# A change to a kernel

A Trainium2 kernel in raw Bass. Each change is traced through the code before it is run; then its result is given, and at the end why.

## The inputs

From the reference program:

~~~python
kernel_name = 'mk_xattn_seq_d1_seqx_r2_3ba68d'
~~~

The reference program's inputs, by name, type and shape:

~~~text
x: float32 [2, 2048, 512]
ctx_1024: float32 [2, 154, 512]
mask_BxS2_ik0: int32 [2, 154]
L0_xattn_ln0_w: float32 [512]
L0_xattn_ln0_b: float32 [512]
L0_xattn_qkv_w: float32 [1536, 512]
L0_xattn_sa_proj_w: float32 [512, 512]
L0_xattn_ln1_w: float32 [512]
L0_xattn_ln1_b: float32 [512]
L0_xattn_q_w: float32 [512, 512]
L0_xattn_k_w: float32 [512, 512]
L0_xattn_v_w: float32 [512, 512]
L0_xattn_ca_proj_w: float32 [512, 512]
L0_xattn_ln2_w: float32 [512]
L0_xattn_ln2_b: float32 [512]
L0_xattn_fc1_w: float32 [2048, 512]
L0_xattn_fc1_b: float32 [2048]
L0_xattn_fc2_w: float32 [512, 2048]
L0_xattn_fc2_b: float32 [512]
~~~

## The kernel

This version passes the check below. Parts that the changes do not touch are left out, as marked.

~~~python
import math
from contextlib import ExitStack
import concourse.bass as bass
from concourse import mybir
P = 128
ALU = mybir.AluOpType
ACT = mybir.ActivationFunctionType
F32 = mybir.dt.float32
F32R = mybir.dt.float32r
I32 = mybir.dt.int32
AX_X = mybir.AxisListType.X
HEAD_DIM = 32
HEADS_PER_GROUP = P // HEAD_DIM
TOK = 512
SUB = TOK // P
EPS = 1e-5
MASK_BIAS = -10000.0
class Memory:
# ... lines 19 to 23 left out
        self.nc.all_engine_barrier()
    def sbuf(self, name, shape, dtype=F32):
        return self.stack.enter_context(self.nc.sbuf_tensor(f"{self.phase}_{name}", shape, dtype))
    def psum(self, name, shape):
        return self.stack.enter_context(self.nc.psum_tensor(f"{self.phase}_{name}", shape, F32))
    def sem(self, name):
        self.sems.append(self.nc.alloc_semaphore(f"{self.phase}_{name}"))
        return self.sems[-1]
def wait_alone(eng, sem, value, passed):
    eng.wait_ge(sem, value)
    eng.sem_inc(passed, 1)
def product(nc, out, left, right, first, last):
    (left_high, left_low), (right_high, right_low) = left, right
    nc.tensor.matmul(out, left_high, right_high, start=first, stop=False)
    nc.tensor.matmul(out, left_high, right_low, start=False, stop=False)
    return nc.tensor.matmul(out, left_low, right_high, start=False, stop=last)
def make_identity(nc, pool, identity, ident_done):
    nc.gpsimd.memset(identity[:], 0.0).then_inc(ident_done, 1)
    pool.wait_ge(ident_done, 1)
    nc.gpsimd.affine_select(out=identity[:], in_=identity[:], compare_op=ALU.not_equal, fill=1.0, base=0,
                            pattern=[[-1, P]], channel_multiplier=1).then_inc(ident_done, 1)
def token_phase(nc, name, x_in, ln_w, ln_b, attn=None, proj_w=None, x_out=None, v_w=None, v_out=None,
                qk=(), xn_out=None):
    dim = x_in.shape[1]
    tiles = x_in.shape[0] // TOK
    chunks = dim // P
    out_groups = dim // P
    n_v = SUB if v_w is not None else 0
    n_qk = len(qk) * out_groups
    n_out = n_v + n_qk
    n_early = n_out - out_groups if n_out > out_groups else n_out // 2
    slots = 4
    weights = ([proj_w] if proj_w is not None else []) + ([v_w] if v_w is not None else []) + [w for w, _ in qk]
    i_proj = 0
    i_v = 1 if proj_w is not None else 0
    i_qk = i_v + (1 if v_w is not None else 0)
    with ExitStack() as stack:
        m = Memory(nc, stack, name)
        w_raw = m.sbuf("w_raw", [P, 2, chunks, dim])
        w_high = m.sbuf("w_high", [P, len(weights), chunks, dim], F32R) if weights else None
        w_low = m.sbuf("w_low", [P, len(weights), chunks, dim], F32R) if weights else None
        gain = m.sbuf("gain", [P, chunks])
        shift = m.sbuf("shift", [P, chunks])
        identity = m.sbuf("identity", [P, P])
        x = m.sbuf("x", [P, 2, SUB, dim])
        stats = m.sbuf("stats", [P, SUB, 6])
        moments = m.sbuf("moments", [P, SUB, 2])
        var = m.sbuf("var", [P, SUB])
        rstd = m.sbuf("rstd", [P, SUB])
        minus_half = m.sbuf("minus_half", [P, SUB])
        xn = m.sbuf("xn", [P, 2, SUB, dim])
        xt = m.sbuf("xt", [P, chunks, TOK])
        xt_high = m.sbuf("xt_high", [P, 2, chunks, TOK], F32R)
        xt_low = m.sbuf("xt_low", [P, 2, chunks, TOK], F32R)
        if attn is not None:
            a_raw = m.sbuf("a_raw", [P, 2, chunks, TOK])
            a_high = m.sbuf("a_high", [P, 2, chunks, TOK], F32R)
            a_low = m.sbuf("a_low", [P, 2, chunks, TOK], F32R)
        if n_qk:
            r_high = m.sbuf("r_high", [P, slots, TOK], F32R)
# ... lines 84 to 91 stand in the diff
        ln_loaded = m.sem("ln_loaded")
        ident_done = m.sem("ident_done")
        waits_passed = m.sem("waits_passed")
        x_loaded = [m.sem(f"x_loaded{u}") for u in range(2)]
        a_loaded = [m.sem(f"a_loaded{u}") for u in range(2)]
        a_high_done = m.sem("a_high_done")
        a_ready = m.sem("a_ready")
        x_stored = [m.sem(f"x_stored{u}") for u in range(2)]
        proj_done = m.sem("proj_done")
        x_ready = m.sem("x_ready")
        stats_done = m.sem("stats_done")
        moments_done = m.sem("moments_done")
        var_done = m.sem("var_done")
        rstd_done = m.sem("rstd_done")
        xn_ready = m.sem("xn_ready")
        turn_done = m.sem("turn_done")
        xt_done = m.sem("xt_done")
        xt_high_done = m.sem("xt_high_done")
        xt_ready = m.sem("xt_ready")
        xt_stored = [m.sem(f"xt_stored{u}") for u in range(2)]
        result_done = m.sem("result_done")
        high_done = m.sem("high_done")
        result_read = m.sem("result_read")
        stored = [m.sem(f"stored{k}") for k in range(slots)]
        v_stored = [m.sem(f"v_stored{s}") for s in range(SUB)]
        x_view = x_in.rearrange("(t s p) d -> t p s d", p=P, s=SUB)
        with nc.Block() as block:
            @block.sync
            def _(sp):
                def load_attn(t, u):
                    sp.dma_start(a_raw[:, u], attn.rearrange("(c p) t -> p c t", p=P)[:, :, bass.ds(t * TOK, TOK)]
                                 ).then_inc(a_loaded[u], 16)
                def load_x(t, u):
                    sp.dma_start(x[:, u], x_view[t]).then_inc(x_loaded[u], 16)
                if attn is not None:
                    load_attn(0, 0)
                load_x(0, 0)
                sp.dma_start(gain[:], ln_w).then_inc(ln_loaded, 16)
                sp.dma_start(shift[:], ln_b).then_inc(ln_loaded, 16)
                for k, w in enumerate(weights):
                    if k >= 2:
                        sp.wait_ge(w_ready, k - 1)
                    sp.dma_start(w_raw[:, k % 2], w.rearrange("(c p) n -> p c n", p=P)).then_inc(w_loaded[k % 2], 16)
                if attn is not None:
                    load_attn(1, 1)
                load_x(1, 1)
                def store_results(t, u, items):
                    for n in items:
                        wait_alone(sp, result_read, t * n_out + n + 1, waits_passed)
                        if n < n_v:
                            sp.dma_start(v_out[bass.ds(t * TOK + n * P, P), :], v_sb[:, n]).then_inc(v_stored[n], 16)
                        else:
                            k = n - n_v
                            to, group = qk[k // out_groups][1], k % out_groups
# ... lines 146 to 155 stand in the diff
                            x_stored[u], 16)
                    if xn_out is not None:
                        wait_alone(sp, xt_ready, chunks * (t + 1), waits_passed)
                        for part, src in ((0, xt_high), (1, xt_low)):
                            sp.dma_start(xn_out[part].rearrange("(c p) t -> p c t", p=P)[:, :, bass.ds(t * TOK, TOK)],
                                         src[:, u].bitcast(F32)).then_inc(xt_stored[u], 16)
                    if reload:
                        wait_alone(sp, xn_ready, SUB * (t + 1), waits_passed)
# ... lines 164 to 175 stand in the diff
                    if xn_out is not None:
                        sp.wait_ge(xt_stored[u], 32 * tiles // 2)
                for k in range(slots if n_qk else 0):
                    sp.wait_ge(stored[k], 32 * tiles * (n_qk // slots))
                for s in range(n_v):
                    sp.wait_ge(v_stored[s], 16 * tiles)
            @block.gpsimd
            def _(pool):
                make_identity(nc, pool, identity, ident_done)
                nc.gpsimd.memset(minus_half[:], -0.5).then_inc(ident_done, 1)
                pool.wait_ge(ident_done, 3)
                def inverse_root(t):
                    pool.wait_ge(var_done, 2 * (t + 1))
                    nc.gpsimd.tensor_tensor(rstd[:], var[:], minus_half[:], ALU.pow).then_inc(rstd_done, 1)
                with pool.Fori(0, tiles) as t:
                    inverse_root(t)
            @block.tensor
            def _(pe):
                def w_parts(k, c, cols):
# ... lines 195 to 257 stand in the diff
                    for c in range(chunks):
# ... lines 259 to 269 stand in the diff
                        if n < n_v:
                            continue
# ... lines 272 to 278 stand in the diff
                        act.wait_ge(proj_done, SUB * (t - 1))
                    nc.scalar.activation(a_high[:, u], a_raw[:, u], ACT.Copy).then_inc(a_high_done, 1)
                if attn is not None:
                    high_attn(0, 0)
                for k in range(len(weights)):
                    act.wait_ge(w_loaded[k % 2], 16 * (k // 2 + 1))
# ... lines 285 to 295 stand in the diff
                split_turned(0, 0)
                body(0, 0, True, True)
                body(1, 1, True, True)
                with act.Fori(1, tiles // 2 - 1) as pair:
                    body(2 * pair, 0, True, True)
                    body(2 * pair + 1, 1, True, True)
                body(tiles - 2, 0, True, False)
                body(tiles - 1, 1, False, False)
            @block.vector
            def _(dve):
                def norm(t, u):
                    dve.wait_ge(x_loaded[u], 16 * (t // 2 + 1))
# ... lines 308 to 314 stand in the diff
                        if proj_w is not None:
                            dve.wait_ge(x_ready, SUB * t + s + 1)
                        return nc.vector.bn_stats(stats[:, s], x[:, u, s]).then_inc(stats_done, 1)
                    def moments_of(s):
                        nc.vector.bn_aggr(moments[:, s], stats[:, s]).then_inc(moments_done, 1)
                    def var_of(a, b):
                        dve.wait_ge(moments_done, SUB * t + b)
                        nc.vector.tensor_scalar(var[:, a:b], moments[:, a:b, 1], EPS, None, ALU.add).then_inc(var_done, 1)
                    half = SUB // 2
                    for s in range(half):
                        stats_of(s)
                    dve.wait_ge(stats_done, SUB * t + half)
                    for s in range(half, SUB):
                        stats_of(s)
                    for s in range(half):
                        moments_of(s)
                    dve.wait_ge(stats_done, SUB * (t + 1))
                    var_of(0, half)
                    for s in range(half, SUB):
                        moments_of(s)
                    var_of(half, SUB)
                    dve.wait_ge(rstd_done, t + 1)
                    for s in range(SUB):
                        nc.vector.tensor_scalar(xn[:, u, s], x[:, u, s], moments[:, s, 0:1], rstd[:, s:s + 1],
                                                ALU.subtract, ALU.mult).then_inc(xn_ready, 1)
                def low_turned(t, u):
                    for c in range(chunks):
                        dve.wait_ge(xt_high_done, chunks * t + c + 1)
                        nc.vector.tensor_tensor(xt_low[:, u, c], xt[:, c], xt_high[:, u, c].bitcast(F32),
                                                ALU.subtract).then_inc(xt_ready, 1)
                def low_parts(t, items):
                    for n in items:
# ... lines 347 to 370 stand in the diff
                for k in range(len(weights)):
                    dve.wait_ge(w_high_done, k + 1)
                    nc.vector.tensor_tensor(w_low[:, k], w_raw[:, k % 2], w_high[:, k].bitcast(F32),
                                            ALU.subtract).then_inc(w_ready, 1)
                    if k == 0:
                        norm(0, 0)
                if attn is not None:
                    low_attn(1, 1)
                low_turned(0, 0)
                body(0, 0, True, True)
                body(1, 1, True, True)
                with dve.Fori(1, tiles // 2 - 1) as pair:
                    body(2 * pair, 0, True, True)
                    body(2 * pair + 1, 1, True, True)
                body(tiles - 2, 0, True, False)
                body(tiles - 1, 1, False, False)
def order_of_work(steps, heads, n_parts, products, sums, n_sums, first_steps, item_cost):
    group_cost = 4.3
    exp_cost = 2.2
    bank_turn = 4.6
    pool_cost = 20.8
    signal = 1.2
    products, sums = list(products), list(sums)
    order = []
    clock = 0.0
    second = first = 0
    second_end = [-9.0, -9.0]
    item_read = [-9.0, -9.0]
    exp_end = []
    exp_free, pool_free = 0.0, 22.0
    sum_ready = {}
    while second < steps * heads or first < n_parts or products or sums:
        behind = first < n_parts * (second / heads / first_steps + 0.02)
        choices = []
        if second < steps * heads and first >= min(n_parts, n_parts * (second / heads / first_steps - 0.04)):
            if second // heads - 4 not in [n + of * steps for _, (_, n, of) in products]:
                choices.append((second_end[-2] + bank_turn, 0, "second"))
        if first < n_parts and behind:
            choices.append((item_read[-2] + signal if first % 2 == 0 else 0.0, 1, "first"))
        if products:
            step, (_, n, of) = products[0]
            if second >= step * heads and (of == -1 or len(exp_end) >= heads * (n + 1)):
                late = second >= (step - 1) * heads + 6
                choices.append((exp_end[heads * (n + 1) - 1] + signal if of == 0 else 0.0, 0.5 if late else 2, "product"))
        if sums:
            step, (_, n, of) = sums[0]
            if second >= step * heads and of == -1:
                choices.append(((22.0 if n == n_sums - 1 else 4.0) + signal, 2.5, "sum"))
            elif second >= step * heads and n in sum_ready:
                choices.append((sum_ready[n] + signal, 2.5, "sum"))
        if not choices:
            choices = [(0.0, 0, "first" if first < n_parts else "product" if products else "sum")]
        ready = [choice for choice in choices if choice[0] <= clock]
        start, _, what = min(ready, key=lambda choice: choice[1]) if ready else min(choices)
        clock = max(clock, start)
        if what == "second":
            order.append(("second", second, 0))
            clock += 1
            second_end.append(clock)
            exp_free = max(exp_free + 0.2, clock + 0.9) + exp_cost
# ... lines 431 to 441 left out
        else:
            order.append((products if what == "product" else sums).pop(0)[1])
            clock += group_cost
    return order
def attention_phase(nc, name, q_t, k_t, v, out, keys, tiles_per_stage, mask_rows=None):
# ... lines 447 to 457 left out
    masked = mask_rows is not None
# ... lines 459 to 478 left out
    n_turned = n_max if n_max <= 32 else P
# ... lines 480 to 534 left out
    for job, n in position.items():
# ... lines 536 to 545 left out
        for j, tiles in enumerate(sets):
            if what == "second" and number == heads * (steps - n_k + tiles[-1]) + heads - 1:
                traffic.append((n, "k", j, of))
            if what == "weigh" and number == steps - n_k + tiles[-1]:
# ... lines 550 to 552 left out
    with ExitStack() as stack:
# ... lines 554 to 558 left out
        v_sb = m.sbuf("v_sb", [P, n_k, P])
# ... lines 560 to 564 left out
        row_max = m.sbuf("row_max", [P, n_turned])
# ... lines 566 to 571 left out
        first = m.psum("first", [P, 2, item_banks * TOK])
        second = m.psum("second", [P, 2, TOK])
        weighted = m.psum("weighted", [P, n_acc, TOK])
        total = m.psum("total", [P, n_acc, TOK])
# ... lines 576 to 586 left out
        turned = m.sem("turned")
# ... lines 588 to 598 left out
        waits_passed = m.sem("waits_passed")
        def ge(eng, sem, value, alone=False):
            if isinstance(value, int) and value <= 0:
                return
            if alone and not isinstance(value, int):
                wait_alone(eng, sem, value, waits_passed)
# ... lines 605 to 608 left out
        with nc.Block() as block:
            @block.sync
            def _(sp):
                def stacked(dst, src, parts, rows, cols, sem):
                    for j, part in enumerate(parts):
                        sp.dma_start(dst[j * HEAD_DIM:(j + 1) * HEAD_DIM].bitcast(F32),
                                     src[part, rows, cols].rearrange("(a d) t -> d a t", d=HEAD_DIM)).then_inc(sem, 16)
# ... lines 616 to 635 left out
                def load_v(g, j):
                    b, group = group_of(g)
                    k0, n = sets[j][0], len(sets[j])
                    sp.dma_start(v_sb[0:width, k0:k0 + n],
# ... lines 640 to 644 left out
                def load_q_hold(i, h):
                    group, cols = query_slice(i)
                    a, n = head_sets[h][0], len(head_sets[h])
                    stacked(q_hold[:, a:a + n], q_t, (0, 1, 0), bass.ds(group * P + a * HEAD_DIM, n * HEAD_DIM), cols,
                            q_hold_loaded[h])
                def load_q_move(i):
                    group, cols = query_slice(i)
                    stacked(q_move[:, i % 2], q_t, (0, 1, 0), bass.ds(group * P, P), cols, q_move_loaded)
# ... lines 653 to 657 left out
                def store_out(i, r):
                    n = i * r_tiles + r
                    ge(sp, mean_done, n + 1, alone=True)
                    group, cols = query_slice(i, r, TOK)
                    sp.dma_start(out[bass.ds(group * P, P), cols], mean[:, r % n_acc]).then_inc(out_stored[r % n_acc], 16)
                def stage(i, g, qt):
                    first_one = isinstance(i, int) and i == 0
                    last = isinstance(i, int) and i == stages - 1
                    last2 = isinstance(i, int) and i >= stages - 2
                    new_next = (qt + 1) % stages_per_group == 0 and not last
                    new_after = (qt + 2) % stages_per_group == 0 and not last2
                    after = (i + 2) // stages_per_group if isinstance(i, int) or stages_per_group == 1 else g + 1
# ... lines 670 to 709 left out
                with sp.Fori(peel, groups - 2) as g:
# ... lines 711 to 721 left out
            def _(pool):
# ... lines 723 to 726 left out
                def add_pairs(i):
                    for p in range(n_sums):
# ... lines 729 to 731 left out
                        nc.gpsimd.tensor_tensor(pair_sum[0:width, p % 2], expo[0:width, t % p_slots],
                                                expo[0:width, (t + 1) % p_slots], ALU.add).then_inc(pair_done, 1)
                add_pairs(0)
                with pool.Fori(1, stages) as i:
                    add_pairs(i)
            @block.tensor
            def _(pe):
                def first_pass(i, part):
# ... lines 740 to 747 left out
                    if long:
                        mm = nc.tensor.matmul(first[:, n % 2, half * TOK:(half + 1) * TOK],
# ... lines 750 to 752 left out
                    else:
                        mm = nc.tensor.matmul(first[:, n % 2, half * keys:(half + 1) * keys],
                                              q_hold[0:score_rows, a, (s + half) * P:(s + half + 1) * P],
                                              k_move[0:score_rows, a], start=True, stop=True)
                    if half == 1:
                        mm.then_inc(first_done, 1)
                def turn_max(i):
                    ge(pe, row_max_done, i + 1)
                    nc.tensor.transpose(first[0:n_turned, 0, 0:P], row_max[:], identity[:]).then_inc(turned, 1)
                def second_pass(i, n):
                    t, a = n // heads, n % heads
                    r, k = t // n_k, t % n_k
                    if a == 0 and r == 0:
                        for j, tiles in enumerate(sets):
                            if k == tiles[0]:
# ... lines 768 to 775 left out
                def weigh(i, t):
                    r, k = t // n_k, t % n_k
                    if r == 0:
                        for j, tiles in enumerate(sets):
                            if k == tiles[0]:
# ... lines 781 to 784 left out
                    for a in range(heads):
                        cols = slice(a * HEAD_DIM, (a + 1) * HEAD_DIM)
                        mm = nc.tensor.matmul(weighted[cols, r % n_acc], v_sb[0:width, k, cols],
                                              expo[0:width, t % p_slots, a], start=k == 0, stop=k == n_k - 1)
                    mm.then_inc(weighted_done, 1)
                def add_up(i, p):
# ... lines 791 to 794 left out
                    for a in range(heads):
                        cols = slice(a * HEAD_DIM, (a + 1) * HEAD_DIM)
                        mm = nc.tensor.matmul(total[cols, r % n_acc], ones[0:width], pair_sum[0:width, p % 2, a],
                                              start=k == 0, stop=k == sums_per_tile - 1)
                    mm.then_inc(total_done, 1)
# ... lines 800 to 819 left out
                with pe.Fori(1, stages - 1) as i:
# ... lines 821 to 828 left out
            def _(act):
# ... lines 830 to 838 left out
                def take_weighted(i, r):
# ... lines 840 to 842 left out
                    nc.scalar.activation(unscaled[:], weighted[:, r % n_acc], ACT.Copy).then_inc(weighted_read, 1)
                def take_total(i, r):
# ... lines 845 to 847 left out
                    nc.scalar.activation(sums[:], total[:, r % n_acc], ACT.Copy).then_inc(sums_read, 1)
# ... lines 849 to 859 left out
                with act.Fori(1, stages) as i:
# ... lines 861 to 863 left out
            def _(dve):
# ... lines 865 to 871 left out
                def maxima(i, n):
# ... lines 873 to 880 left out
                    else:
                        if n == 0:
                            ge(dve, turned, i)
# ... lines 884 to 887 left out
                def split_max(i):
                    if long:
                        ge(dve, first_read, n_reads * i + n_items)
                        ge(dve, turned, i)
                        nc.vector.tensor_reduce(row_max[:, 0:n_max], part_max[:], AX_X, ALU.max).then_inc(row_max_done, 1)
                    ge(dve, max_loaded, 32 * i)
                    ge(dve, turned, i + 1)
# ... lines 895 to 898 left out
                def divide(i, r, part):
                    n = i * r_tiles + r
                    if part < 2:
                        ge(dve, sums_read, n + 1)
                        ge(dve, mean_done, n)
                        cols = slice(part * (TOK // 2), (part + 1) * (TOK // 2))
                        nc.vector.reciprocal(inverse[:, cols], sums[:, cols]).then_inc(inverse_done, 1)
# ... lines 906 to 930 left out
                with dve.Fori(1, stages - 1) as i:
# ... lines 932 to 937 left out
def context_phase(nc, ctx_t, mask, k_w, v_w, k_t, v, mask_rows):
    dim, keys = ctx_t.shape
    batches, batch_keys = mask.shape
    chunks = dim // P
# ... lines 942 to 944 left out
    with ExitStack() as stack:
# ... lines 946 to 954 left out
        v_sb = m.sbuf("v_sb", [P, pieces, dim])
        mask_raw = m.sbuf("mask_raw", [batches, batch_keys], I32)
        bias = m.sbuf("bias", [batches, batch_keys])
        bias_high = m.sbuf("bias_high", [batches, batch_keys], F32R)
        bias_low = m.sbuf("bias_low", [batches, batch_keys], F32R)
        result = m.psum("result", [P, 4 + pieces, TOK])
# ... lines 961 to 963 left out
        high_done = m.sem("high_done")
# ... lines 965 to 970 left out
        with nc.Block() as block:
            @block.sync
            def _(sp):
# ... lines 974 to 984 left out
                for n in range(pieces):
                    sp.wait_ge(result_ready, chunks + n + 1)
                    sp.dma_start(v[n * piece:(n + 1) * piece, :], v_sb[0:piece, n]).then_inc(stored, 16)
                sp.wait_ge(stored, 16 * (2 + 2 * chunks + pieces))
            @block.scalar
            def _(act):
                act.wait_ge(c_loaded, 16)
                nc.scalar.activation(c_high[:], c_raw[:], ACT.Copy).then_inc(high_done, 1)
                for k in range(2):
                    act.wait_ge(w_loaded[k], 16)
                    nc.scalar.activation(w_high[:, k], raw[:, k], ACT.Copy).then_inc(high_done, 1)
                for g in range(chunks):
                    act.wait_ge(product_done, g + 1)
                    nc.scalar.activation(k_high[:, g], result[:, g, 0:keys], ACT.Copy).then_inc(k_high_done, 1)
            @block.vector
            def _(dve):
                dve.wait_ge(high_done, 1)
                nc.vector.tensor_tensor(c_low[:], c_raw[:], c_high[:].bitcast(F32), ALU.subtract).then_inc(split_done, 1)
                for k in range(2):
                    dve.wait_ge(high_done, k + 2)
# ... lines 1005 to 1007 left out
                nc.vector.tensor_scalar(bias[:], mask_raw[:], -1.0, 1.0, ALU.mult, ALU.add).then_inc(bias_done, 1)
                dve.wait_ge(bias_done, 1)
                nc.vector.tensor_scalar(bias[:], bias[:], MASK_BIAS * math.sqrt(HEAD_DIM), None,
                                        ALU.mult).then_inc(bias_done, 1)
                dve.wait_ge(bias_done, 2)
                nc.vector.tensor_copy(bias_high[:], bias[:]).then_inc(bias_done, 1)
                dve.wait_ge(bias_done, 3)
                nc.vector.tensor_tensor(bias_low[:], bias[:], bias_high[:].bitcast(F32), ALU.subtract).then_inc(bias_done, 1)
                for g in range(chunks):
                    dve.wait_ge(k_high_done, g + 1)
                    nc.vector.tensor_tensor(k_low[:, g], result[:, g, 0:keys], k_high[:, g].bitcast(F32),
                                            ALU.subtract).then_inc(result_ready, 1)
                for n in range(pieces):
                    dve.wait_ge(product_done, chunks + n + 1)
                    nc.vector.tensor_copy(v_sb[0:piece, n], result[0:piece, chunks + n]).then_inc(result_ready, 1)
            @block.tensor
            def _(pe):
                pe.wait_ge(split_done, 2)
                for g in range(chunks):
                    for c in range(chunks):
                        cols = slice(g * P, (g + 1) * P)
                        mm = product(nc, result[:, g, 0:keys], (w_high[:, 0, c, cols], w_low[:, 0, c, cols]),
                                     (c_high[:, c], c_low[:, c]), c == 0, c == chunks - 1)
                    mm.then_inc(product_done, 1)
                pe.wait_ge(split_done, 3)
                for n in range(pieces):
                    for c in range(chunks):
                        cols = slice(n * piece, (n + 1) * piece)
                        mm = product(nc, result[0:piece, chunks + n], (c_high[:, c, cols], c_low[:, c, cols]),
                                     (w_high[:, 1, c], w_low[:, 1, c]), c == 0, c == chunks - 1)
                    mm.then_inc(product_done, 1)
def mlp_phase(nc, x_in, xn, w1, b1, w2, b2, out):
    dim, hidden = w1.shape
    tiles = x_in.shape[0] // TOK
    chunks = dim // P
# ... lines 1043 to 1047 left out
    slots = 2
    with ExitStack() as stack:
# ... lines 1050 to 1057 left out
        xt_high = m.sbuf("xt_high", [P, 2, chunks, TOK], F32R)
# ... lines 1059 to 1061 left out
        h_high = m.sbuf("h_high", [P, slots, TOK], F32R)
        h_low = m.sbuf("h_low", [P, slots, TOK], F32R)
        hidden_sum = m.psum("hidden_sum", [P, ring, TOK])
        out_sum = m.psum("out_sum", [P, SUB, TOK])
        w_loaded = [m.sem(f"w_loaded{k}") for k in range(2)]
        w_high_done = m.sem("w_high_done")
        w_ready = m.sem("w_ready")
# ... lines 1069 to 1079 left out
        waits_passed = m.sem("waits_passed")
        def in_sums(eng, body):
            body(0, 0)
            body(1, 1)
            with eng.Fori(1, tiles // 2 - 1) as pair:
                body(2 * pair, 0)
                body(2 * pair + 1, 1)
            body(tiles - 2, 0)
            body(tiles - 1, 1)
        with nc.Block() as block:
            @block.sync
            def _(sp):
                x_view = x_in.rearrange("(t s p) d -> t p s d", p=P, s=SUB)
                out_view = out.rearrange("(t s p) d -> t p s d", p=P, s=SUB)
                def load(t, u):
                    for part, to in ((0, xt_high), (1, xt_low)):
# ... lines 1096 to 1098 left out
                def load_set(k):
                    j = k // 2
                    if k >= 2:
                        sp.wait_ge(w_ready, k - 1)
# ... lines 1103 to 1114 left out
                def traffic(t, u):
                    wait_alone(sp, out_done, SUB * (t + 1), waits_passed)
                    sp.dma_start(out_view[t], x[:, u]).then_inc(stored[u], 16)
                    if not (isinstance(t, int) and t >= tiles - 2):
                        wait_alone(sp, stored[u], 16 * (t // 2 + 1), waits_passed)
                        load(t + 2, u)
                in_sums(sp, traffic)
                for u in range(2):
                    sp.wait_ge(stored[u], 16 * tiles // 2)
            @block.tensor
            def _(pe):
                def first_product(t, u, j):
                    if j == 0:
                        pe.wait_ge(xn_loaded[u], 32 * (t // 2 + 1))
                    if isinstance(t, int) and t == 0 and j % per_set == 0:
                        pe.wait_ge(w_ready, 2 * (j // per_set) + 1)
                    if not (isinstance(t, int) and t == 0 and j < ring):
                        pe.wait_ge(gelu_done, steps * t + j - ring + 1)
                    cols = slice(j % per_set * P, (j % per_set + 1) * P)
                    for c in range(chunks):
                        mm = product(nc, hidden_sum[:, j % ring],
                                     (w1_high[:, j // per_set, c, cols], w1_low[:, j // per_set, c, cols]),
                                     (xt_high[:, u, c], xt_low[:, u, c]), c == 0, c == chunks - 1)
                    mm.then_inc(hidden_done, 1)
                def second_product(t, j):
                    if isinstance(t, int) and t == 0 and j % per_set == 0:
                        pe.wait_ge(w_ready, 2 * (j // per_set) + 2)
                    pe.wait_ge(h_ready, steps * t + j + 1)
                    for s in range(SUB):
                        if j == 0 and not (isinstance(t, int) and t == 0):
                            pe.wait_ge(out_done, SUB * (t - 1) + s + 1)
                        cols = slice(s * P, (s + 1) * P)
                        mm = product(nc, out_sum[:, s], (h_high[:, j % slots, cols], h_low[:, j % slots, cols]),
                                     (w2_high[:, j // per_set, j % per_set], w2_low[:, j // per_set, j % per_set]),
                                     j == 0, j == steps - 1)
                    mm.then_inc(h_used, 1)
                def tile(t, u):
                    for j in range(steps):
# ... lines 1153 to 1155 left out
                        elif not (isinstance(t, int) and t == 0):
                            second_product(t - 1, steps - lag + j)
                in_sums(pe, tile)
                for j in range(steps - lag, steps):
                    second_product(tiles - 1, j)
            @block.scalar
            def _(act):
                def gelu(t, j):
                    act.wait_ge(hidden_done, steps * t + j + 1)
                    if not (isinstance(t, int) and t == 0 and j < 2):
                        act.wait_ge(h_ready, steps * t + j - 1)
                    nc.scalar.activation(h[:, j % 2], hidden_sum[:, j % ring], ACT.Gelu,
                                         bias=b1_col[:, j:j + 1]).then_inc(gelu_done, 1)
                def split_high(k):
                    act.wait_ge(w_loaded[k % 2], 16 * (k // 2 + 1))
                    to = w1_high if k % 2 == 0 else w2_high
                    nc.scalar.activation(to[:, k // 2], raw[:, k % 2], ACT.Copy).then_inc(w_high_done, 1)
# ... lines 1173 to 1180 left out
            def _(dve):
                def split_h(t, j):
                    dve.wait_ge(gelu_done, steps * t + j + 1)
                    if not (isinstance(t, int) and t == 0 and j < slots):
                        dve.wait_ge(h_used, steps * t + j - slots + 1)
                    nc.vector.tensor_copy(h_high[:, j % slots], h[:, j % 2]).then_inc(h_high_done, 1)
                    dve.wait_ge(h_high_done, steps * t + j + 1)
                    nc.vector.tensor_tensor(h_low[:, j % slots], h[:, j % 2], h_high[:, j % slots].bitcast(F32),
                                            ALU.subtract).then_inc(h_ready, 1)
                def add_bias(t, u):
                    dve.wait_ge(x_loaded[u], 16 * (t // 2 + 1))
                    for s in range(SUB):
                        nc.vector.tensor_tensor(x[:, u, s], x[:, u, s], b2_row[:], ALU.add).then_inc(bias_added, 1)
                def finish(t, u):
                    dve.wait_ge(h_used, steps * (t + 1))
                    dve.wait_ge(bias_added, SUB * (t + 1))
                    for s in range(SUB):
                        nc.vector.tensor_tensor(x[:, u, s], out_sum[:, s], x[:, u, s], ALU.add).then_inc(out_done, 1)
                def tile(t, u):
                    for j in range(steps):
                        split_h(t, j)
                        if j == lag - 1 and not (isinstance(t, int) and t == 0):
# ... lines 1203 to 1205 left out
                for k in range(2 * sets):
                    dve.wait_ge(w_high_done, k + 1)
                    high, low = (w1_high, w1_low) if k % 2 == 0 else (w2_high, w2_low)
                    nc.vector.tensor_tensor(low[:, k // 2], raw[:, k % 2], high[:, k // 2].bitcast(F32),
                                            ALU.subtract).then_inc(w_ready, 1)
                dve.wait_ge(bias_loaded, 32)
                in_sums(dve, tile)
                finish(tiles - 1, 1)
def transformer_block(nc, x, ctx_t, mask, ln0_w, ln0_b, wq, wk, wv, sa_w, ln1_w, ln1_b, cq_w, ck_w, cv_w, ca_w,
# ... lines 1215 to 1234 left out
    token_phase(nc, "mid", x, ln1_w, ln1_b, attn=self_t, proj_w=sa_w, x_out=x1, qk=[(cq_w, cq_t)])
    attention_phase(nc, "cross", cq_t, ck_t, cv, cross_t, batch_keys, 4, mask_rows)
    token_phase(nc, "late", x1, ln2_w, ln2_b, attn=cross_t, proj_w=ca_w, x_out=x2, xn_out=xn_t)
    mlp_phase(nc, x2, xn_t, fc1_w, fc1_b, fc2_w, fc2_b, out)
def kernel(**inputs):
# ... lines 1240 to 1244 left out
    def turned(a):
# ... lines 1246 to 1252 left out
    arrays = {
        "x": np.ascontiguousarray(x.reshape(batches * length, dim)),
        "ctx_t": turned(arr("ctx_1024").reshape(-1, dim)),
        "mask": np.ascontiguousarray(arr("mask_BxS2_ik0")),
        "ln0_w": columns(w["ln0_w"]), "ln0_b": columns(w["ln0_b"]),
        "wq": turned(w["qkv_w"][0:dim]), "wk": turned(w["qkv_w"][dim:2 * dim]), "wv": turned(w["qkv_w"][2 * dim:]),
        "sa_w": turned(w["sa_proj_w"]),
        "ln1_w": columns(w["ln1_w"]), "ln1_b": columns(w["ln1_b"]),
        "cq_w": turned(w["q_w"]), "ck_w": turned(w["k_w"]), "cv_w": turned(w["v_w"]), "ca_w": turned(w["ca_proj_w"]),
        "ln2_w": columns(w["ln2_w"]), "ln2_b": columns(w["ln2_b"]),
        "fc1_w": turned(w["fc1_w"]), "fc1_b": columns(w["fc1_b"]),
        "fc2_w": turned(w["fc2_w"]), "fc2_b": np.ascontiguousarray(w["fc2_b"]),
# ... lines 1265 to 1272 left out
~~~

## The check

Each version is built for the chip and then run in the instruction-level simulator with its race detector on. The run must end, and the outputs must be finite and agree with the reference within bounds. A version can fail by a data race, a semaphore race, a deadlock, NaN or inf, wrong values, a read of memory that it has not written, or a refusal by the build. The simulator fills memory that was never written with NaN and refuses most reads of bytes that still belong to an earlier tile.

## Change 1, to the kernel above

~~~diff
--- before.py
+++ after.py
@@ -84,8 +84,12 @@
             r_low = m.sbuf("r_low", [P, slots, TOK], F32R)
         if n_v:
             v_sb = m.sbuf("v_sb", [P, SUB, dim])
-        turned = m.psum("turned", [P, 4, TOK])
-        result = m.psum("result", [P, 4, TOK])
+        n_proj = SUB if attn is not None else 0
+        n_result = 0 if not n_out else 2 if n_proj else 4
+        n_turned = min(chunks, 8 - n_result - n_proj)
+        projected = m.psum("projected", [P, n_proj, TOK]) if n_proj else None
+        turned = m.psum("turned", [P, n_turned, TOK])
+        result = m.psum("result", [P, n_result, TOK]) if n_result else None
         w_loaded = [m.sem(f"w_loaded{k}") for k in range(2)]
         w_high_done = m.sem("w_high_done")
         w_ready = m.sem("w_ready")
@@ -146,10 +150,7 @@
                             for part, src in ((0, r_high), (1, r_low)):
                                 sp.dma_start(to[part, group * P:(group + 1) * P, bass.ds(t * TOK, TOK)],
                                              src[:, k % slots].bitcast(F32)).then_inc(stored[k % slots], 16)
-                def tile_traffic(t, u, reload):
-                    if reload and attn is not None:
-                        wait_alone(sp, a_ready, t + 1, waits_passed)
-                        load_attn(t + 2, u)
+                def tile_traffic(t, u, reload, reload_attn):
                     if x_out is not None:
                         wait_alone(sp, x_ready, SUB * (t + 1), waits_passed)
                         sp.dma_start(x_out.rearrange("(t s p) d -> t p s d", p=P, s=SUB)[t], x[:, u]).then_inc(
@@ -164,12 +165,20 @@
                         if x_out is not None:
                             wait_alone(sp, x_stored[u], 16 * (t // 2 + 1), waits_passed)
                         load_x(t + 2, u)
+                    if reload_attn and attn is not None:
+                        wait_alone(sp, a_ready, t + 2, waits_passed)
+                        load_attn(t + 3, 1 - u)
                     store_results(t, u, range(n_out))
-                with sp.Fori(0, tiles // 2 - 1) as pair:
-                    tile_traffic(2 * pair, 0, True)
-                    tile_traffic(2 * pair + 1, 1, True)
-                tile_traffic(tiles - 2, 0, False)
-                tile_traffic(tiles - 1, 1, False)
+                if attn is not None:
+                    sp.wait_ge(a_ready, 1)
+                    load_attn(2, 0)
+                with sp.Fori(0, tiles // 2 - 2) as pair:
+                    tile_traffic(2 * pair, 0, True, True)
+                    tile_traffic(2 * pair + 1, 1, True, True)
+                tile_traffic(tiles - 4, 0, True, True)
+                tile_traffic(tiles - 3, 1, True, False)
+                tile_traffic(tiles - 2, 0, False, False)
+                tile_traffic(tiles - 1, 1, False, False)
                 for u in range(2):
                     if x_out is not None:
                         sp.wait_ge(x_stored[u], 16 * tiles // 2)
@@ -195,63 +204,65 @@
                     return w_high[:, k, c, cols], w_low[:, k, c, cols]
                 def project(t, u):
                     pe.wait_ge(a_ready, t + 1)
-                    pe.wait_ge(w_ready, i_proj + 1)
+                    if isinstance(t, int) and t == 0:
+                        pe.wait_ge(w_ready, i_proj + 1)
                     for s in range(SUB):
-                        if not (isinstance(t, int) and t == 0):
-                            pe.wait_ge(xt_high_done, chunks * (t - 1) + s + 1)
+                        if not (isinstance(t, int) and SUB * t + s - n_proj < 0):
+                            pe.wait_ge(x_ready, SUB * t + s - n_proj + 1)
                         cols = slice(s * P, (s + 1) * P)
                         for c in range(chunks):
-                            mm = product(nc, turned[:, s], (a_high[:, u, c, cols], a_low[:, u, c, cols]),
+                            mm = product(nc, projected[:, s % n_proj], (a_high[:, u, c, cols], a_low[:, u, c, cols]),
                                          w_parts(i_proj, c, slice(0, dim)), c == 0, c == chunks - 1)
                         mm.then_inc(proj_done, 1)
                 def turn(t, u):
+                    pe.wait_ge(xn_ready, SUB * (t + 1))
                     for c in range(chunks):
-                        if c == 0:
-                            pe.wait_ge(xn_ready, SUB * (t + 1))
-                        if proj_w is None and not (isinstance(t, int) and t == 0):
-                            pe.wait_ge(xt_high_done, chunks * (t - 1) + c + 1)
+                        if not (isinstance(t, int) and chunks * t + c - n_turned < 0):
+                            pe.wait_ge(xt_high_done, chunks * t + c - n_turned + 1)
                         for s in range(SUB):
-                            mm = nc.tensor.transpose(turned[:, c, s * P:(s + 1) * P],
+                            mm = nc.tensor.transpose(turned[:, c % n_turned, s * P:(s + 1) * P],
                                                      xn[:, u, s, c * P:(c + 1) * P], identity[:])
                         mm.then_inc(turn_done, 1)
                 def results(t, u, items):
                     for n in items:
-                        if not (isinstance(t, int) and t == 0 and n < 4):
-                            pe.wait_ge(result_read, t * n_out + n - 3)
+                        if not (isinstance(t, int) and t == 0 and n < n_result):
+                            pe.wait_ge(result_read, t * n_out + n - n_result + 1)
                         for c in range(chunks):
                             if n < n_v:
-                                mm = product(nc, result[:, n % 4],
+                                mm = product(nc, result[:, n % n_result],
                                              (xt_high[:, u, c, n * P:(n + 1) * P], xt_low[:, u, c, n * P:(n + 1) * P]),
                                              w_parts(i_v, c, slice(0, dim)), c == 0, c == chunks - 1)
                             else:
                                 k = n - n_v
                                 group = k % out_groups
-                                mm = product(nc, result[:, n % 4],
+                                mm = product(nc, result[:, n % n_result],
                                              w_parts(i_qk + k // out_groups, c, slice(group * P, (group + 1) * P)),
                                              (xt_high[:, u, c], xt_low[:, u, c]), c == 0, c == chunks - 1)
                         mm.then_inc(result_done, 1)
-                def body(t, u, has_next):
-                    if has_next and proj_w is not None:
-                        project(t + 1, 1 - u)
+                def body(t, u, has_next, has_second):
                     if n_out:
                         pe.wait_ge(xt_ready, chunks * (t + 1))
                         if isinstance(t, int) and t == 0:
                             pe.wait_ge(w_ready, len(weights))
                         results(t, u, range(n_early))
+                    if has_second and attn is not None:
+                        project(t + 2, u)
                     if has_next:
                         turn(t + 1, 1 - u)
                     results(t, u, range(n_early, n_out))
                 pe.wait_ge(ident_done, 2)
-                if proj_w is not None:
+                if attn is not None:
                     project(0, 0)
                 turn(0, 0)
-                body(0, 0, True)
-                body(1, 1, True)
+                if attn is not None:
+                    project(1, 1)
+                body(0, 0, True, True)
+                body(1, 1, True, True)
                 with pe.Fori(1, tiles // 2 - 1) as pair:
-                    body(2 * pair, 0, True)
-                    body(2 * pair + 1, 1, True)
-                body(tiles - 2, 0, True)
-                body(tiles - 1, 1, False)
+                    body(2 * pair, 0, True, True)
+                    body(2 * pair + 1, 1, True, True)
+                body(tiles - 2, 0, True, False)
+                body(tiles - 1, 1, False, False)
             @block.scalar
             def _(act):
                 def split_turned(t, u):
@@ -259,11 +270,11 @@
                         act.wait_ge(turn_done, chunks * t + c + 1)
                         if not (isinstance(t, int) and t == 0):
                             act.wait_ge(xt_ready, chunks * (t - 1) + c + 1)
-                        nc.scalar.activation(xt[:, c], turned[:, c], ACT.Identity, bias=shift[:, c:c + 1],
+                        nc.scalar.activation(xt[:, c], turned[:, c % n_turned], ACT.Identity, bias=shift[:, c:c + 1],
                                              scale=gain[:, c:c + 1]).then_inc(xt_done, 1)
                         if xn_out is not None and not (isinstance(t, int) and t < 2):
                             act.wait_ge(xt_stored[u], 32 * (t // 2))
-                        nc.scalar.activation(xt_high[:, u, c], turned[:, c], ACT.Identity, bias=shift[:, c:c + 1],
+                        nc.scalar.activation(xt_high[:, u, c], turned[:, c % n_turned], ACT.Identity, bias=shift[:, c:c + 1],
                                              scale=gain[:, c:c + 1]).then_inc(xt_high_done, 1)
                 def high_parts(t, items):
                     for n in items:
@@ -272,7 +283,7 @@
                         k = n - n_v
                         act.wait_ge(result_done, t * n_out + n + 1)
                         act.wait_ge(stored[k % slots], 32 * (t * (n_qk // slots) + k // slots))
-                        nc.scalar.activation(r_high[:, k % slots], result[:, n % 4], ACT.Copy).then_inc(high_done, 1)
+                        nc.scalar.activation(r_high[:, k % slots], result[:, n % n_result], ACT.Copy).then_inc(high_done, 1)
                 def high_attn(t, u):
                     act.wait_ge(a_loaded[u], 16 * (t // 2 + 1))
                     if not (isinstance(t, int) and t < 2):
@@ -285,11 +296,11 @@
                     nc.scalar.activation(w_high[:, k], w_raw[:, k % 2], ACT.Copy).then_inc(w_high_done, 1)
                 act.wait_ge(ln_loaded, 32)
                 def body(t, u, has_next, has_second):
+                    if has_second and attn is not None:
+                        high_attn(t + 2, u)
                     high_parts(t, range(n_early))
                     if has_next:
                         split_turned(t + 1, 1 - u)
-                    if has_second and attn is not None:
-                        high_attn(t + 2, u)
                     high_parts(t, range(n_early, n_out))
                 if attn is not None:
                     high_attn(1, 1)
@@ -308,7 +319,7 @@
                     for s in range(SUB):
                         if proj_w is not None:
                             dve.wait_ge(proj_done, SUB * t + s + 1)
-                            nc.vector.tensor_tensor(x[:, u, s], turned[:, s], x[:, u, s], ALU.add).then_inc(x_ready, 1)
+                            nc.vector.tensor_tensor(x[:, u, s], projected[:, s % n_proj], x[:, u, s], ALU.add).then_inc(x_ready, 1)
                     if not (isinstance(t, int) and t == 0):
                         dve.wait_ge(xn_ready, SUB * t)
                     def stats_of(s):
@@ -347,24 +358,24 @@
                         if n < n_v:
                             dve.wait_ge(result_done, t * n_out + n + 1)
                             dve.wait_ge(v_stored[n], 16 * t)
-                            nc.vector.tensor_copy(v_sb[:, n], result[:, n % 4]).then_inc(result_read, 1)
+                            nc.vector.tensor_copy(v_sb[:, n], result[:, n % n_result]).then_inc(result_read, 1)
                         else:
                             k = n - n_v
                             dve.wait_ge(high_done, t * n_qk + k + 1)
-                            nc.vector.tensor_tensor(r_low[:, k % slots], result[:, n % 4],
+                            nc.vector.tensor_tensor(r_low[:, k % slots], result[:, n % n_result],
                                                     r_high[:, k % slots].bitcast(F32), ALU.subtract).then_inc(result_read, 1)
                 def low_attn(t, u):
                     dve.wait_ge(a_high_done, t + 1)
                     nc.vector.tensor_tensor(a_low[:, u], a_raw[:, u], a_high[:, u].bitcast(F32), ALU.subtract).then_inc(
                         a_ready, 1)
                 def body(t, u, has_next, has_second):
+                    if has_second and attn is not None:
+                        low_attn(t + 2, u)
                     if has_next:
                         norm(t + 1, 1 - u)
                     low_parts(t, range(n_early))
                     if has_next:
                         low_turned(t + 1, 1 - u)
-                    if has_second and attn is not None:
-                        low_attn(t + 2, u)
                     low_parts(t, range(n_early, n_out))
                 if attn is not None:
                     low_attn(0, 0)
~~~

### Trace

1. The hunks, in order.
 - PSUM allocation: `projected` (`n_proj` banks), `turned` (`n_turned`) and `result` (`n_result`, or None) replace 4+4 banks.
 - SP: the attn reload moves. It is now `load_attn(t + 3, 1 - u)` after `a_ready >= t + 2`, placed before `store_results`. A pre-loop `load_attn(2, 0)` is added and two more tiles are peeled.
 - PE: `project` writes `projected` and waits on `x_ready`. `turn` cycles `n_turned` banks under `xt_high_done`. `results` cycles `n_result` banks. `project(t + 2, u)` runs in `body(t)`, and `project(1, 1)` is added to the prologue.
 - ACT: bank indices change, and `high_attn(t + 2, u)` moves to the front of the body.
 - DVE: `norm` reads `projected`, bank indices change, and `low_attn(t + 2, u)` moves to the front.

2. Bank totals. A full-width V product into a TOK-wide bank gives dim 512, so chunks = 4 and out_groups = 4.
 - The V/QK phase without attn has n_proj 0, n_result 4, n_turned min(4, 8) limited to 8-4-0 = 4, for a total of 8.
 - "mid" has n_out 4, n_proj 4, n_result 2, n_turned 2, for a total of 8.
 - "late" has n_out 0, n_proj 4, n_result 0, n_turned 4, for a total of 8.
 Each bank is 512 fp32 = 2 KiB, so all 16 KiB are used and not exceeded. In "late" `result` is None and every loop over `n` is empty, so `n % n_result` is never evaluated.

3. Phase without attn. The turn wait is 4t + c - 4 + 1 = 4(t-1) + c + 1, as before. The result wait is 12t + n - 3, with the same n < 4 guard. `project` is not called, and the add in `norm` stands under `if proj_w is not None`, so `s % n_proj` with n_proj 0 is never reached. The SP additions are guarded by `attn is not None`. The schedule is equivalent.

4. `turned` with two banks in "mid".
 - Turn(0): c = 0 and 1 have no wait. c = 2 writes bank 0 after `xt_high_done >= 1`, and c = 3 writes bank 1 after 2.
 - Turn(1): c = 0 waits for 4+0-2+1 = 3, which is chunk 2 of tile 0, the last owner of bank 0.
 - A middle trip with t = 5, c = 1 waits 20+1-1 = 20, chunk 3 of tile 4, bank 1.
 The increment sits on the second of two ACT reads of that bank, and the first precedes it on the same FIFO engine. Does PE block ACT here? From PE, ACT needs only `turn_done` for chunk c, which is incremented per chunk before PE's wait for a later chunk. Chunk 2 needs chunk 0's split, and the split needs turn_done 1. There is no cycle.

5. `projected`. Project(t) at s waits `x_ready >= 4(t-1) + s + 1`, the DVE add of tile t-1, sub s, from the same bank. Project(0) skips it by the guard `SUB * t + s - n_proj < 0`. Project(1) needs 1..4 from norm(0). DVE reads bank s only after `proj_done >= 4t + s + 1`. Different owners of one bank are therefore ordered both ways, which the Trainium skill's PSUM page asks for by bank. Each s has its own bank, so `start` at c == 0 clears only its own bits.

6. `result` in "mid". At t = 0, n = 2 waits `result_read >= 1`. At t = 1, n = 0 waits 4-1 = 3, item 2 of tile 0, bank 0. n = 1 waits 4, item 3. ACT's read of an item precedes DVE's through `high_done`, and DVE's carries `result_read`. Nothing is left unordered.

7. `a_high`/`a_low` slots. Now that `high_attn(t + 2, u)` is first, can it overwrite parts still being read? It waits `proj_done >= 4(t + 1)`, exactly project(0..t) finished, and project(t) was the slot's last reader. For t = 1 this is project(1), in the PE prologue. `low_attn` waits `a_high_done >= t + 3`, which follows that wait, so `a_low` is covered too.

8. `a_raw` and `a_loaded`. Load 2 goes to slot 0 after `a_ready >= 1`, so both ACT and DVE have read tile 0, and ACT's wait for 16 has passed. Traffic(0) loads tile 3 to slot 1 after `a_ready >= 2`. Traffic(1) loads tile 4 to slot 0 after 3. The slot 1-u equals (t+3) mod 2. The last load is t = tiles-4, giving tiles-1, and tiles-3 passes False. The loads are then 0, 1, 2, 3..tiles-1, each once. `load_x(t + 2)` runs for t through tiles-3, also once each. The loop covers 0..tiles-5, followed by four peeled calls.

9. `xn` reuse. Norm(t+1) writes xn[1-u], last read by turn(t-1). Formerly project(t+1) followed turn(t); now it precedes turn(t). Is the old read still finished? Project(t+1) is issued in PE body(t-1), after turn(t-1) in body(t-2), and PE matmuls complete in program order. For norm(1), slot 1 is fresh. For norm(2), project(2) follows turn(0). DVE's own `low_turned(t)` also waited on `xt_high_done` for tile t, which is stronger.

10. `xt_high` reuse. Split(t+1) overwrites slot 1-u, which results(t-1) read in "mid". Turn(t+1) follows results(t-1) on PE, so `turn_done` implies they finished. In "late" the readers are DMAs, and `xt_stored[u] >= 32 * (t // 2)` remains. `xt_low` follows `xt_high_done`.

11. Prologue in "mid".
 - DVE: low_attn(0), w_low 0, norm(0), w_low 1, low_attn(1), low_turned(0).
 - ACT: high_attn(0), both weights, high_attn(1), split(0).
 - PE: project(0) needs a_ready 1 and w_ready 1; turn(0) needs norm(0), then split(0) for chunk 2; project(1) needs a_ready 2.
 DVE never waits on project(1) before providing those. SP issues tile 1 of attn before waiting `a_ready >= 1`. `low_attn(0, 0)` is printed at the end of the diff, ahead of the weight loop. This starts.

12. Steady state, body(t).
 - ACT's high_attn(t+2) needs load t+2 from traffic(t-1). That traffic needs x_ready 4t, xn_ready 4t, a_ready t+1, and store_results(t-2), all finished by the end of body(t-2).
 - DVE's low_attn(t+2) then passes. Norm(t+1) needs project(t+1), issued in PE body(t-1), and load_x(t+1) from traffic(t-1).
 - PE early results 0 and 1 need result_read 4t-1 and 4t, given by DVE's late parts of t-1.
 - Project(t+2) needs a_ready t+3 and x_ready from norm(t+1), both ahead of `low_parts` on DVE, so the two-bank result ring does not block it.
 - High_parts early needs stored 32t, from store_results(t-1). Traffic(t-1) has no wait on body(t).
 - Late item 2 needs item 0 read, by low_parts early after norm(t+1).
 Each dependency points backward, so the suspected deadlock does not form.

13. "late" steady state. PE has no xt_ready wait, but turn(t+1) waits `xt_high_done` at 4t+c+1. SP waits `xt_ready >= 4(t+1)` before loading tile t+3, given by low_turned(t) in body(t-1). The load is needed only by body(t+1).

14. Last trips. Body(tiles-3) issues project(tiles-1). Body(tiles-2) issues none and turns the last tile. Body(tiles-1) does only results. ACT and DVE use the same `has_second` flags, so counts match. Removing the repeated `w_ready` wait leaves the t = 0 wait in front on the same queue.

15. Weighing. No fault was found. The riskiest new access is PE overwriting `projected` two tiles ahead, closed by `pe.wait_ge(x_ready, SUB * t + s - n_proj + 1)`. Next is a_raw's reload, closed by `wait_alone(sp, a_ready, t + 2, waits_passed)`. The forecast is that the version passes.

Verdict before the run: it passes the check (chance of passing: 90 in 100).

### Result

The version passed the check.

## Why change 1 passed

A near version deadlocked:

~~~text
DeadlockException: Deadlock detected!
simulate(): machine quiescent with 48 timeline(s) still parked — deadlock:
  core 0 I-6379: parked on SemWait { wait: SyncWait { sync_type: semaphore, id: 130, ant_name: Some("mid_result_read"), wait_mode: sem_ge_reg, wait_value: None, wait_reg: Some("SP_tmp_6376") }, receive_overhead_ns: 0 }
  core 0 I-6609: parked on SemWait { wait: SyncWait { sync_type: semaphore, id: 119, ant_name: Some("mid_var_done"), wait_mode: sem_ge_reg, wait_value: None, wait_reg: Some("Pool_tmp_6606") }, receive_overhead_ns: 35 }
[cut]
~~~

From that version to this one (the hunks that bear on the fault; 4 others are left out):

~~~diff
--- before.py
+++ after.py
@@ -85,6 +85,6 @@
         if n_v:
             v_sb = m.sbuf("v_sb", [P, SUB, dim])
-        n_result = 4 if n_out else 0
-        n_proj = (8 - n_result) // 2 if attn is not None else 0
+        n_proj = SUB if attn is not None else 0
+        n_result = 0 if not n_out else 2 if n_proj else 4
         n_turned = min(chunks, 8 - n_result - n_proj)
         projected = m.psum("projected", [P, n_proj, TOK]) if n_proj else None
~~~

The delicate place is the wait in `project`: `pe.wait_ge(x_ready, SUB * t + s - n_proj + 1)`. With `n_proj = SUB if attn is not None else 0`, `project(t + 2)` waits for 4(t+1)+s+1, which are the adds of `norm(t + 1)`. DVE issues those in `body(t)` before `low_parts` and `low_turned`, and their products were issued one PE body earlier.

The near version had `n_proj = (8 - n_result) // 2`, which is 2 in "mid". In PE `body(0)`, `project(2, 0)` at s = 2 then waits for x_ready 9, the first add of tile 2. That add is in `norm(2)`, issued in DVE `body(1)`, behind `low_turned(1)` of `body(0)`. `low_turned(1)` needs `turn(1)`, which PE issues after `project(2)`, so the cycle is closed.

The message shows SP parked on `mid_result_read` and Pool on `mid_var_done`. Likely these are the unread late results of tile 0 and the variance of tile 2. The PE and DVE waits are not in the printed part. "late" had `n_result` 0 and so four `projected` banks in both versions, which fits a stall in "mid".

The rule, that a wait must not need an increment queued behind it through another engine, comes from the code.

The trace in hindsight. The forecast was right. Step 12 decided it: "Project(t+2) needs a_ready t+3 and x_ready from norm(t+1)", both ahead of `low_parts`. Step 5 gives the value that makes this so, 4(t-1)+s+1.

Recounted: the `turned` wait at t = 5, c = 1 is 20; the "mid" result waits are 4t-1 and 4t; `proj_done` in `high_attn(t + 2, u)` is 4(t+1); the last attn load is tiles-1. 

Step 3's "12t + n - 3" assumes two `qk` entries beside V, in a call that is left out. Step 2's dim 512 is inferred. The pass settles in the simulator the doubts about deadlock in steps 4, 11 and 12; behaviour on a chip is not run.

To carry over. When a producer is moved ahead of its consumer and its ring of banks is resized, compute for each ring size which tile's read the wait names, and check that this read is issued before anything that depends on work behind the wait.
